# MoE down-projection rewritten as direct fp32 matmuls on the resident expert weights, with the split of the hidden activations and of w2 removed

A Trainium2 kernel in raw Bass, reviewed for correctness before it was run.

## The reference

~~~python
import numpy as np
import jax
import jax.numpy as jnp
def _softmax(x, axis=-1):
    return jax.nn.softmax(x, axis=axis)
def _gelu(x):
    return jax.nn.gelu(x, approximate=True)
def _silu(x):
    return jax.nn.silu(x)
def _sigmoid(x):
    return jax.nn.sigmoid(x)
def _layernorm(x, axis=-1, eps=1e-05):
    m = jnp.mean(x, axis=axis, keepdims=True)
    v = jnp.var(x, axis=axis, keepdims=True)
    return (x - m) / jnp.sqrt(v + eps)
def _scatter_add(tgt, idx, src, axis=0):
    return tgt.at[idx].add(src)
def _segment_sum(src, seg, n):
    return jax.ops.segment_sum(src, seg, n)
kernel_name = 'mk_macaron_d1_jaxref_r8_01b902'
def setup_inputs(seed: int=0):
    np.random.seed(seed)
    _w = jnp.asarray
    def _L0_attn_setup():
        import jax, jax.numpy as jnp
        import numpy as np
        EPS = 1e-12
        def _ln(x, g, b):
            m = x.mean(-1, keepdims=True)
            v = x.var(-1, keepdims=True)
            return (x - m) / jnp.sqrt(v + EPS) * g + b
        def _shift(x):
            return jnp.pad(x[:, :-1], ((0, 0), (1, 0), (0, 0)))
        key = jax.random.key(seed)
        ks = jax.random.split(key, 20)
        B, T, H = (4, 256, 256)
        I = 4 * H
        f32 = jnp.float32
        def gamma(k):
            return 1.0 + 0.1 * jax.random.normal(k, (H,), f32)
        def beta(k):
            return 0.1 * jax.random.normal(k, (H,), f32)
        def w(k, i, o):
            return 0.02 * jax.random.normal(k, (i, o), f32)
        return {'x': jax.random.normal(ks[0], (B, T, H), f32), 'ln1_g': gamma(ks[1]), 'ln1_b': beta(ks[2]), 'ln2_g': gamma(ks[3]), 'ln2_b': beta(ks[4]), 'tm_g': gamma(ks[5]), 'tm_b': beta(ks[6]), 'time_decay': -(0.2 + jax.random.uniform(ks[7], (H,), f32)), 'time_first': jax.random.uniform(ks[8], (H,), f32), 'Wk': w(ks[9], H, H), 'Wv': w(ks[10], H, H), 'Wr': w(ks[11], H, H), 'Wo': w(ks[12], H, H), 'bo': jnp.zeros((H,), f32), 'cm_g': gamma(ks[13]), 'cm_b': beta(ks[14]), 'Wck': w(ks[15], H, I), 'Wcv': w(ks[16], I, H), 'Wcr': w(ks[17], H, H)}
    _L0_attn_in = _L0_attn_setup()
    def _L0_ffn_setup():
        import jax, jax.numpy as jnp
        import numpy as np
        B, S, D = (2, 256, 256)
        H, KV, HD = (16, 4, 128)
        E, F, TOPK = (8, 512, 2)
        THETA = 1000000.0
        EPS = 1e-05
        def rmsnorm(x, w):
            var = jnp.mean(jnp.square(x), axis=-1, keepdims=True)
            return x * jax.lax.rsqrt(var + EPS) * w
        def rope_cos_sin(seq_len):
            inv_freq = 1.0 / THETA ** (jnp.arange(0, HD, 2, dtype=jnp.float32) / HD)
            ang = jnp.arange(seq_len, dtype=jnp.float32)[:, None] * inv_freq[None, :]
            return (jnp.cos(ang)[None, :, None, :], jnp.sin(ang)[None, :, None, :])
        def apply_rope(x, cos, sin):
            x1, x2 = jnp.split(x, 2, axis=-1)
            return jnp.concatenate([x1 * cos - x2 * sin, x2 * cos + x1 * sin], axis=-1)
        def attention(x, wq, wk, wv, wo):
            b, s, _ = x.shape
            q = (x @ wq).reshape(b, s, H, HD)
            k = (x @ wk).reshape(b, s, KV, HD)
            v = (x @ wv).reshape(b, s, KV, HD)
            cos, sin = rope_cos_sin(s)
            q = apply_rope(q, cos, sin)
            k = apply_rope(k, cos, sin)
            rep = H // KV
            k = jnp.repeat(k, rep, axis=2)
            v = jnp.repeat(v, rep, axis=2)
            scores = jnp.einsum('bqhd,bkhd->bhqk', q, k) / np.sqrt(HD)
            causal = jnp.tril(jnp.ones((s, s), dtype=bool))
            scores = jnp.where(causal[None, None], scores, jnp.finfo(scores.dtype).min)
            probs = jax.nn.softmax(scores, axis=-1)
            out = jnp.einsum('bhqk,bkhd->bqhd', probs, v).reshape(b, s, H * HD)
            return out @ wo
        def moe(x, gate_w, w1, w3, w2):
            b, s, d = x.shape
            xt = x.reshape(b * s, d)
            logits = xt @ gate_w
            topv, topi = jax.lax.top_k(logits, TOPK)
            probs = jax.nn.softmax(topv, axis=-1)
            w = jnp.zeros_like(logits)
            for kk in range(TOPK):
                w = w + jax.nn.one_hot(topi[:, kk], E, dtype=logits.dtype) * probs[:, kk:kk + 1]
            out = jnp.zeros_like(xt)
            for e in range(E):
                h = jax.nn.silu(xt @ w1[e]) * (xt @ w3[e])
                out = out + w[:, e:e + 1] * (h @ w2[e])
            return out.reshape(b, s, d)
        key = jax.random.key(seed)
        ks = jax.random.split(key, 10)
        init = lambda k, shape: jax.random.normal(k, shape, jnp.float32) * 0.02
        return {'hidden_states': jax.random.normal(ks[0], (B, S, D), jnp.float32), 'norm1_w': jnp.ones((D,), jnp.float32), 'norm2_w': jnp.ones((D,), jnp.float32), 'wq': init(ks[1], (D, H * HD)), 'wk': init(ks[2], (D, KV * HD)), 'wv': init(ks[3], (D, KV * HD)), 'wo': init(ks[4], (H * HD, D)), 'gate_w': init(ks[5], (D, E)), 'w1': init(ks[6], (E, D, F)), 'w3': init(ks[7], (E, D, F)), 'w2': init(ks[8], (E, F, D))}
    _L0_ffn_in = _L0_ffn_setup()
    _d = {'L0_attn_x': _L0_attn_in['x'], 'L0_attn_ln1_g': _L0_attn_in['ln1_g'], 'L0_attn_ln1_b': _L0_attn_in['ln1_b'], 'L0_attn_ln2_g': _L0_attn_in['ln2_g'], 'L0_attn_ln2_b': _L0_attn_in['ln2_b'], 'L0_attn_tm_g': _L0_attn_in['tm_g'], 'L0_attn_tm_b': _L0_attn_in['tm_b'], 'L0_attn_time_decay': _L0_attn_in['time_decay'], 'L0_attn_time_first': _L0_attn_in['time_first'], 'L0_attn_Wk': _L0_attn_in['Wk'], 'L0_attn_Wv': _L0_attn_in['Wv'], 'L0_attn_Wr': _L0_attn_in['Wr'], 'L0_attn_Wo': _L0_attn_in['Wo'], 'L0_attn_bo': _L0_attn_in['bo'], 'L0_attn_cm_g': _L0_attn_in['cm_g'], 'L0_attn_cm_b': _L0_attn_in['cm_b'], 'L0_attn_Wck': _L0_attn_in['Wck'], 'L0_attn_Wcv': _L0_attn_in['Wcv'], 'L0_attn_Wcr': _L0_attn_in['Wcr'], 'L0_ffn_norm1_w': _L0_ffn_in['norm1_w'], 'L0_ffn_norm2_w': _L0_ffn_in['norm2_w'], 'L0_ffn_wq': _L0_ffn_in['wq'], 'L0_ffn_wk': _L0_ffn_in['wk'], 'L0_ffn_wv': _L0_ffn_in['wv'], 'L0_ffn_wo': _L0_ffn_in['wo'], 'L0_ffn_gate_w': _L0_ffn_in['gate_w'], 'L0_ffn_w1': _L0_ffn_in['w1'], 'L0_ffn_w3': _L0_ffn_in['w3'], 'L0_ffn_w2': _L0_ffn_in['w2']}
    _x0 = _d['L0_attn_x']
    _d['L0_attn_x'] = jax.random.normal(jax.random.fold_in(jax.random.key(seed), 1), (1, 1024, 256), dtype=_x0.dtype)
    del _x0
    return _d
def reference(L0_attn_x, L0_attn_ln1_g, L0_attn_ln1_b, L0_attn_ln2_g, L0_attn_ln2_b, L0_attn_tm_g, L0_attn_tm_b, L0_attn_time_decay, L0_attn_time_first, L0_attn_Wk, L0_attn_Wv, L0_attn_Wr, L0_attn_Wo, L0_attn_bo, L0_attn_cm_g, L0_attn_cm_b, L0_attn_Wck, L0_attn_Wcv, L0_attn_Wcr, L0_ffn_norm1_w, L0_ffn_norm2_w, L0_ffn_wq, L0_ffn_wk, L0_ffn_wv, L0_ffn_wo, L0_ffn_gate_w, L0_ffn_w1, L0_ffn_w3, L0_ffn_w2):
    def _L0_attn_ref(x, ln1_g, ln1_b, ln2_g, ln2_b, tm_g, tm_b, time_decay, time_first, Wk, Wv, Wr, Wo, bo, cm_g, cm_b, Wck, Wcv, Wcr):
        import jax, jax.numpy as jnp
        import numpy as np
        EPS = 1e-12
        def _ln(x, g, b):
            m = x.mean(-1, keepdims=True)
            v = x.var(-1, keepdims=True)
            return (x - m) / jnp.sqrt(v + EPS) * g + b
        def _shift(x):
            return jnp.pad(x[:, :-1], ((0, 0), (1, 0), (0, 0)))
        B, T, H = x.shape
        x1 = _ln(x, ln1_g, ln1_b)
        xln = _ln(x1, tm_g, tm_b)
        xs = _shift(xln)
        mix = xln * time_first + xs * (1.0 - time_first)
        v = xln @ Wv
        r = jax.nn.sigmoid(mix @ Wr)
        dec = jnp.exp(time_decay[None, :] * (T - 1 - jnp.arange(T))[:, None])
        vmix = jnp.einsum('bth,th->bh', v, dec)[:, None, :]
        time_out = r * (vmix @ Wo + bo)
        x2 = x + time_out
        xc = _ln(_ln(x2, ln2_g, ln2_b), cm_g, cm_b)
        xcs = _shift(xc)
        kc = jnp.square(jax.nn.relu(xcs @ Wck))
        vc = kc @ Wcv
        rc = jax.nn.sigmoid(xc @ Wcr)
        return x2 + rc * vc
    def _L0_ffn_ref(hidden_states, norm1_w, norm2_w, wq, wk, wv, wo, gate_w, w1, w3, w2):
        import jax, jax.numpy as jnp
        import numpy as np
        B, S, D = (2, 256, 256)
        H, KV, HD = (16, 4, 128)
        E, F, TOPK = (8, 512, 2)
        THETA = 1000000.0
        EPS = 1e-05
        def rmsnorm(x, w):
            var = jnp.mean(jnp.square(x), axis=-1, keepdims=True)
            return x * jax.lax.rsqrt(var + EPS) * w
        def rope_cos_sin(seq_len):
            inv_freq = 1.0 / THETA ** (jnp.arange(0, HD, 2, dtype=jnp.float32) / HD)
            ang = jnp.arange(seq_len, dtype=jnp.float32)[:, None] * inv_freq[None, :]
            return (jnp.cos(ang)[None, :, None, :], jnp.sin(ang)[None, :, None, :])
        def apply_rope(x, cos, sin):
            x1, x2 = jnp.split(x, 2, axis=-1)
            return jnp.concatenate([x1 * cos - x2 * sin, x2 * cos + x1 * sin], axis=-1)
        def attention(x, wq, wk, wv, wo):
            b, s, _ = x.shape
            q = (x @ wq).reshape(b, s, H, HD)
            k = (x @ wk).reshape(b, s, KV, HD)
            v = (x @ wv).reshape(b, s, KV, HD)
            cos, sin = rope_cos_sin(s)
            q = apply_rope(q, cos, sin)
            k = apply_rope(k, cos, sin)
            rep = H // KV
            k = jnp.repeat(k, rep, axis=2)
            v = jnp.repeat(v, rep, axis=2)
            scores = jnp.einsum('bqhd,bkhd->bhqk', q, k) / np.sqrt(HD)
            causal = jnp.tril(jnp.ones((s, s), dtype=bool))
            scores = jnp.where(causal[None, None], scores, jnp.finfo(scores.dtype).min)
            probs = jax.nn.softmax(scores, axis=-1)
            out = jnp.einsum('bhqk,bkhd->bqhd', probs, v).reshape(b, s, H * HD)
            return out @ wo
        def moe(x, gate_w, w1, w3, w2):
            b, s, d = x.shape
            xt = x.reshape(b * s, d)
            logits = xt @ gate_w
            topv, topi = jax.lax.top_k(logits, TOPK)
            probs = jax.nn.softmax(topv, axis=-1)
            w = jnp.zeros_like(logits)
            for kk in range(TOPK):
                w = w + jax.nn.one_hot(topi[:, kk], E, dtype=logits.dtype) * probs[:, kk:kk + 1]
            out = jnp.zeros_like(xt)
            for e in range(E):
                h = jax.nn.silu(xt @ w1[e]) * (xt @ w3[e])
                out = out + w[:, e:e + 1] * (h @ w2[e])
            return out.reshape(b, s, d)
        attn_out = attention(rmsnorm(hidden_states, norm1_w), wq, wk, wv, wo)
        h = hidden_states + attn_out
        out = h + moe(rmsnorm(h, norm2_w), gate_w, w1, w3, w2)
        return out
    x = L0_attn_x
    x = x + 0.5 * _L0_ffn_ref(_layernorm(x, axis=-1), L0_ffn_norm1_w, L0_ffn_norm2_w, L0_ffn_wq, L0_ffn_wk, L0_ffn_wv, L0_ffn_wo, L0_ffn_gate_w, L0_ffn_w1, L0_ffn_w3, L0_ffn_w2)
    x = x + _L0_attn_ref(_layernorm(x, axis=-1), L0_attn_ln1_g, L0_attn_ln1_b, L0_attn_ln2_g, L0_attn_ln2_b, L0_attn_tm_g, L0_attn_tm_b, L0_attn_time_decay, L0_attn_time_first, L0_attn_Wk, L0_attn_Wv, L0_attn_Wr, L0_attn_Wo, L0_attn_bo, L0_attn_cm_g, L0_attn_cm_b, L0_attn_Wck, L0_attn_Wcv, L0_attn_Wcr)
    x = x + 0.5 * _L0_ffn_ref(_layernorm(x, axis=-1), L0_ffn_norm1_w, L0_ffn_norm2_w, L0_ffn_wq, L0_ffn_wk, L0_ffn_wv, L0_ffn_wo, L0_ffn_gate_w, L0_ffn_w1, L0_ffn_w3, L0_ffn_w2)
    return x
_drawn_inputs = setup_inputs
def setup_inputs(seed=0):
    import zlib
    import numpy as np
    out = dict(_drawn_inputs(seed))
    spreads = {'L0_attn_bo': (0.0, 0.408), 'L0_ffn_norm1_w': (1.0, 0.6), 'L0_ffn_norm2_w': (1.0, 0.6)}
    factors = {'L0_attn_ln1_g': 8.0,
     'L0_attn_ln1_b': 8.0,
     'L0_attn_ln2_g': 8.0,
     'L0_attn_ln2_b': 8.0,
     'L0_attn_tm_g': 8.0,
     'L0_attn_tm_b': 8.0,
     'L0_attn_time_decay': 7.235,
     'L0_attn_time_first': 8.0,
     'L0_attn_Wr': 8.0,
     'L0_attn_cm_g': 8.0,
     'L0_attn_cm_b': 8.0,
     'L0_attn_Wck': 3.724,
     'L0_attn_Wcv': 3.359,
     'L0_attn_Wcr': 8.0,
     'L0_ffn_wq': 8.0,
     'L0_ffn_wk': 8.0,
     'L0_ffn_wv': 4.41,
     'L0_ffn_wo': 4.472,
     'L0_ffn_gate_w': 6.514,
     'L0_ffn_w1': 5.836,
     'L0_ffn_w3': 5.73,
     'L0_ffn_w2': 5.739}
    for name, (base, spread) in spreads.items():
        noise = np.random.default_rng([zlib.crc32(name.encode()), seed]).standard_normal(out[name].shape)
        drawn = base * np.exp(spread * noise) if base else spread * noise
        out[name] = jnp.asarray(drawn.astype(out[name].dtype))
    for name, factor in factors.items():
        out[name] = (out[name] * factor).astype(out[name].dtype)
    return out
~~~

## The kernel before

This version passed the check below.

Parts that the change does not touch are left out, as marked.

~~~python
from contextlib import ExitStack
import numpy as np
import concourse.bass as bass
from concourse import mybir
F32 = mybir.dt.float32
F32R = mybir.dt.float32r
BF16 = mybir.dt.bfloat16
I32 = mybir.dt.int32
U32 = mybir.dt.uint32
ALU = mybir.AluOpType
ACT = mybir.ActivationFunctionType
AX = mybir.AxisListType
P = 128
T, D = 1024, 256
NT, DC = T // P, D // P
HEADS, KVH, HD = 16, 4, 128
REP = HEADS // KVH
E, F = 8, 512
FC = F // P
TOPK = 2
NS = (TOPK * T + E * (P - 1)) // P
RI = 1024
IC = RI // P
HALF = 512
SCALE = float(1.0 / np.sqrt(HD))
EPS, EPS_RWKV = 1e-5, 1e-12
BIG = 1e30
THETA = 1000000.0
RES = 2
TURNS = NT * (NT + 1) // 2
SOFT = NT * REP
def turns_before(i):
    return i * (i + 1) // 2
def group_order(more):
    steps = {}
    def add(engine, step, us, place, *before):
        steps[step] = (engine, us, place + DUE.get(step[0], 0.0), [x for x in before if x in steps])
    blocks = [("q1", k, DUE["q1"] + DUE["q1_each"] * k) for k in range(REP)]
# ... lines 39 to 119 left out
EARLY = 2
DUE = {"q1": -0.182, "q1_each": 0.383, "q0": 3.086, "q0_each": 0.322, "scores": -1.558, "max": 2.133, "exp": -0.895,
       "turn": -0.582, "high": 0.85, "low": 0.822, "values": 1.425, "attn_high": -0.768, "attn_low": 0.788,
       "out": -0.274, "added": 2.599, "project": -0.001, "crossed": 2.06, "straight": -2.935, "rotated": 0.513}
SLACK = {"PE": 0.15, "ACT": 0.05, "DVE": 0.15, "Pool": 0}
# ... lines 125 to 140 left out
FIRST = {
# ... lines 142 to 147 left out
C_KEY, C_THR, C_BEFORE, C_SLOT = 0, 8, 72, 136
C_TOKEN = C_SLOT + NS * E
C_ALL = C_TOKEN + NT + 1
ROW = D + 2
def constants():
# ... lines 153 to 163 left out
    small[:, C_THR:C_THR + E * E] = np.tile(P * e, E)
# ... lines 165 to 167 left out
    left = np.tile((T - 1 - np.arange(T, dtype=np.float32))[None, :], (P, 1))
# ... lines 169 to 174 left out
def macaron(nc, a, out, scratch):
    xs_dram, sum_dram, xsave_dram = scratch
    with ExitStack() as ctx:
        def sb(name, shape, dt=F32, c=ctx):
            return c.enter_context(nc.sbuf_tensor(name, shape, dt))
        def sem(name):
            return ctx.enter_context(nc.semaphore(name))
        ps = ctx.enter_context(nc.psum_tensor("ps", [P, 8, 512], F32))
        h = sb("h", [P, NT, D])
        rope = sb("rope", [P, 2, T])
        with ExitStack() as phase:
            sb("x_place", [P, NT, D], c=phase)
            xs = sb("xs", [P, 2, ROW], c=phase)
            ys = sb("ys", [P, 2, D], c=phase)
            xsT = sb("xsT", [P, 2, 2, DC, P], F32R, c=phase)
            hid = sb("hid", [P, 2, F], c=phase)
            hidT = sb("hidT", [P, 2, 2, F], F32R, c=phase)
        with ExitStack() as phase:
            sb("x_place_too", [P, NT, D], c=phase)
            kT_low0 = sb("kT_low0", [P, IC // 2, HALF], F32R, c=phase)
            kT_high = sb("kT_high", [P, IC, HALF], F32R, c=phase)
        probs = sb("probs", [P, 2, REP, T])
        flat = probs[:].rearrange("p a b t -> p (a b t)")
        x = flat[:, 0:NT * D].rearrange("p (t d) -> p t d", t=NT)
        y = flat[:, NT * D:2 * NT * D].rearrange("p (t d) -> p t d", t=NT)
        rows_out = flat[:, NT * D:NT * D + TOPK * NT * ROW].rearrange("p (k t w) -> p k t w", k=TOPK, t=NT)
        gated = flat[:, 0:2 * F].rearrange("p (b n) -> p b n", b=2)
        square = sb("square", [P, 3, P])
        ident = square[:, 0, :]
# ... lines 204 to 236 left out
        with ExitStack() as phase:
            experts = sb("experts", [P, E, 3 * DC * F], c=phase)
            w1 = experts[:, :, 0:DC * F].rearrange("p e (c n) -> p e c n", c=DC)
            w3 = experts[:, :, DC * F:2 * DC * F].rearrange("p e (c n) -> p e c n", c=DC)
            w2 = experts[:, :, 2 * DC * F:].rearrange("p e (c n) -> p e c n", c=FC)
            logits = sb("logits", [P, NT, E], c=phase)
            work = sb("work", [P, NT, E], c=phase)
# ... lines 244 to 246 left out
            key = sb("key", [P, NT], c=phase)
            wts = sb("wts", [P, 2, NT], c=phase)
            count = sb("count", [P, E], c=phase)
            cube = sb("cube", [P, NS, E], c=phase)
            tiles = sb("tiles", [P, E], c=phase)
            first = sb("first", [P, E], c=phase)
            slotf = sb("slotf", [P, 2, NT], c=phase)
            slot = sb("slot", [P, 2, NT], U32, c=phase)
            ownerf = sb("ownerf", [P, NS], c=phase)
            owner = sb("owner", [P, NS], I32, c=phase)
            with ExitStack() as tiles_phase:
                parts13 = sb("parts13", [P, 2, 2, 2 * DC * F], F32R, c=tiles_phase)
                parts2 = sb("parts2", [P, 2, 2, FC * D], F32R, c=tiles_phase)
            xT = sb("xT", [P, DC, 1 + T], c=phase)
            kT_low1 = sb("kT_low1", [P, IC // 2, HALF], F32R, c=phase)
            Wv = sb("Wv", [P, DC, D], c=phase)
            Wr = sb("Wr", [P, DC, D], c=phase)
            Wo = sb("Wo", [P, DC, D], c=phase)
            Wck = sb("Wck", [P, DC, RI], c=phase)
            Wcv = sb("Wcv", [P, IC, D], c=phase)
            Wcr = sb("Wcr", [P, DC, D], c=phase)
            rows = sb("rows", [P, 5, D], c=phase)
        with ExitStack() as phase:
            sb("resident_too", [P, RES, 3 * DC * F], c=phase)
            mixT = sb("mixT", [P, DC, T], c=phase)
# ... lines 272 to 284 left out
        leftv = flat[:, NT * D:NT * D + T]
        N1, N2, TMG, TMB, CMG, CMB, TF, TD = range(8)
        S = {}
        for name in (
            "square_in consts_in experts_in x_in cols_in blank_set blank_out pad_out qkv_in wo_in rwkv_in left_in saved x_back stored "
            "h_ready owner_ready dve_step consts_ready var_ready std_ready y_ready turned xT_ready "
            "w_split wo_split projected_qk projected_v cross_ready straight_ready rotated qk_ready v_high v_low "
            "sines_in qk_sum qk_high "
            "tokT_high scores_ready max_ready exp_done rowinv_ready pool_step "
            "turn_done probsT_high probsT_low pv_done attnT_high attnT_low squared out_ps out_added xT_clear "
            "logits_ps routing_ps routed pick_ready scattered gap_ready gap_exp "
            "rstd_ready rows_copied base_ready base_out meta_ready gate_open added sum_in_first sum_in_last "
            "xs_turned xsT_high xsT_ready up_done silu_done hid_ready hid_turned hidT_high hidT_ready down_done ys_ready "
            "w13_high w13_low w2_high w2_low "
            "mix_ready v_done decay_done decay_used vw_ready u_done r_done r_ready r_used ck_done ck_relu ck_sq "
            "rows_in shift_ready gained scaled biased kT_high kT_ready ck_split ck_split_low xT_high xT_low "
            "cv_done cv_sig cv_used x_final"
        ).split():
            S[name] = sem(name)
        xs_in = [sem("xs_in_even"), sem("xs_in_odd")]
        PAR = [(NS + 1) // 2, NS // 2]
        x_dram = a["L0_attn_x"].rearrange("a (t p) d -> p (a t) d", p=P)
        out_dram = out.rearrange("a (t p) d -> p (a t) d", p=P)
        xsave = xsave_dram.rearrange("(t p) d -> p t d", p=P)
        xs_tiles = xs_dram.rearrange("(n p) d -> p n d", p=P)
        sums = sum_dram.rearrange("(t p) d -> p t d", p=P)
# ... lines 311 to 320 left out
        ORDERS = {more: group_order(more)[0] for more in (True, False)}
        TURN_OF = [0, 4]
# ... lines 323 to 349 left out
        def _(sp):
# ... lines 351 to 368 left out
            def attention_weights(f):
                def load(g, first=False):
                    gg = f * KVH + g
                    sp.dma_start(w_in[:, :, 0:REP * HD], wq_d[:, :, bass.ds(g, 1), :]).then_inc(S["qkv_in"], 16)
                    sp.dma_start(w_in[:, :, REP * HD:REP * HD + HD], wk_d[:, :, bass.ds(g, 1), :]).then_inc(S["qkv_in"], 16)
                    sp.dma_start(w_in[:, :, REP * HD + HD:], wv_d[:, :, bass.ds(g, 1), :]).then_inc(S["qkv_in"], 16)
                    if first:
                        load_constants()
                    sp.dma_start(wo_in[:], wo_d[:, bass.ds(g, 1), :, :]).then_inc(S["wo_in"], 16)
                if f == 0:
                    load(0, True)
# ... lines 380 to 395 left out
            def load_xs(k, par):
                sp.dma_start(xs[:, par, :], xs_tiles[:, bass.ds(2 * k + par, 1), :]).then_inc(xs_in[par], 16)
            def moe(f):
                sp.wait_ge(S["out_ps"], 2 * NT * KVH * (f + 1))
# ... lines 400 to 434 left out
        def _(pool):
            pool.wait_ge(S["consts_ready"], 1)
            pool.wait_ge(S["consts_in"], 16 * 3)
            def split(g_n, dst, src, arrived, need, signal):
# ... lines 439 to 441 left out
                pool.wait_ge(S[signal], 2 * g_n + 1)
                pool.tensor_tensor(dst[:, 1], src, dst[:, 0].bitcast(F32), ALU.subtract).then_inc(S[signal], 1)
            def group(f, g, order):
                grp = Group(f, g, order)
                for what, i, k in order["Pool"]:
# ... lines 447 to 474 left out
                    pool.wait_ge(S["rotated"], 3 * r + 3)
                    pool.tensor_tensor(dst[:, 1], direct, dst[:, 0].bitcast(F32), ALU.subtract).then_inc(S["qk_ready"], 1)
                if order is ORDERS[True]:
                    pool.wait_ge(S["out_ps"], 2 * NT * (grp.gg + 1))
                    split(grp.gg + 1, w_o, wo_in[:], "wo_in", 16, "wo_split")
            def first_weights(f):
                pool.wait_ge(S["w_split"], 2 * KVH * f + 1)
                pool.tensor_tensor(w_qkv[:, 1], w_in[:], w_qkv[:, 0].bitcast(F32), ALU.subtract).then_inc(S["w_split"], 1)
            def attention(f):
                if f == 0:
                    first_weights(f)
                group(f, 0, FIRST)
                if f == 0:
                    split(f * KVH, w_o, wo_in[:], "wo_in", 16, "wo_split")
                with pool.Fori(0, KVH - 1) as g:
                    group(f, g, ORDERS[True])
                group(f, KVH - 1, ORDERS[False])
            def split_w2(f, tau, par):
                e = pool.value_load(owner[0:1, bass.ds(tau, 1)], min_val=0, max_val=E - 1)
                pool.wait_ge(S["w2_high"], NS * f + tau + 1)
                pool.tensor_tensor(parts2[:, par, 1], experts[:, bass.ds(e, 1), 2 * DC * F:], parts2[:, par, 0].bitcast(F32),
                                   ALU.subtract).then_inc(S["w2_low"], 1)
            def add_rows(f, tau, par):
                pool.wait_ge(S["ys_ready"], NS * f + tau + 1)
                if not isinstance(tau, int) or NS * f + tau > 0:
                    pool.wait_ge(S["added"], 16 * (NS * f + tau))
                    pool.wait_ge(S["gate_open"], NS * f + tau)
                pool.tensor_tensor(gatekeeper[:], ones[:, 0:1], ones[:, 0:1], ALU.mult).then_inc(S["gate_open"], 1)
                pool.indirect_dma_start(
                    out=sum_dram, out_offset=bass.IndirectOffsetOnAxis(ap=slot_token[:, par:par + 1], axis=0),
                    in_=ys[:, par, :], in_offset=None, compute_op=ALU.add).then_inc(S["added"], 16)
            def moe(f):
                pool.wait_ge(S["routed"], f + 1)
                pool.wait_ge(S["blank_out"], 16 * (f + 1))
                pool.wait_ge(S["rows_copied"], f + 1)
                for t in range(NT):
                    for k in range(TOPK):
                        pool.indirect_dma_start(
                            out=xs_dram, out_offset=bass.IndirectOffsetOnAxis(ap=slot[:, k, t:t + 1], axis=0),
                            in_=rows_out[:, k, t, :], in_offset=None).then_inc(S["scattered"], 16)
                pool.wait_ge(S["owner_ready"], f + 1)
                split_w2(f, 0, 0)
                pool.wait_ge(S["base_out"], 16 * (f + 1))
                if f == 0:
                    pool.wait_ge(S["pad_out"], 16)
                split_w2(f, 1, 1)
                add_rows(f, 0, 0)
                split_w2(f, 2, 0)
                add_rows(f, 1, 1)
                with pool.Fori(1, (NS - 1) // 2) as k:
                    split_w2(f, 2 * k + 1, 1)
                    add_rows(f, 2 * k, 0)
                    split_w2(f, 2 * k + 2, 0)
                    add_rows(f, 2 * k + 1, 1)
                add_rows(f, NS - 1, 0)
            def add_bias(k):
                for t in range(NT):
                    pool.wait_ge(S["scaled"], NT * (k // 2) + t + 1)
                    pool.tensor_tensor(y[:, t, :], y[:, t, :], rows[:, k, :], ALU.add).then_inc(S["biased"], 1)
            def rwkv():
                pool.wait_ge(S["rows_in"], 16 * 5)
                add_bias(1)
                for n, (parts, weights) in enumerate(((ck_parts, Wck), (cv_parts, Wcv), (cr_parts, Wcr))):
                    pool.wait_ge(S["ck_split"], n + 1)
                    pool.tensor_tensor(parts[:, 1], weights[:], parts[:, 0].bitcast(F32), ALU.subtract
                                       ).then_inc(S["ck_split_low"], 1)
                add_bias(3)
                pool.wait_ge(S["xT_high"], 1)
                pool.tensor_tensor(xT_parts[:, 1, :, 0:1], xT[:, :, 0:1], xT_parts[:, 0, :, 0:1].bitcast(F32), ALU.subtract
                                   ).then_inc(S["xT_low"], 1)
                for t in range(NT):
                    place = slice(1 + t * P, 1 + (t + 1) * P)
                    pool.wait_ge(S["xT_high"], t + 2)
                    pool.tensor_tensor(xT_parts[:, 1, :, place], xT[:, :, place], xT_parts[:, 0, :, place].bitcast(F32),
                                       ALU.subtract).then_inc(S["xT_low"], 1)
                first_weights(1)
                split(KVH, w_o, wo_in[:], "wo_in", 16, "wo_split")
# ... lines 552 to 557 left out
        def _(act):
# ... lines 559 to 563 left out
            def group(f, g, order):
                grp = Group(f, g, order)
                gg = grp.gg
                for what, i, k in order["ACT"]:
# ... lines 568 to 578 left out
                    if what == "qk_high":
                        (direct, _), (_, _, dst) = grp.terms((i, k)), qk_place(i, k)
                        act.wait_ge(S["qk_sum"], len(_first) * f + grp.qk[i, k] + 1)
                        act.activation(dst[:, 0], direct, ACT.Copy).then_inc(S["qk_high"], 1)
                    if what == "v_high":
                        s = grp.slot(("project", "v", i))
# ... lines 585 to 587 left out
                        act.activation(values[:, 0, 4 * i:4 * i + 4, :], ps[:, 2 * s, :].rearrange("p (t n) -> p t n", t=4),
                                       ACT.Copy).then_inc(S["v_high"], 1)
                    if what == "exp":
                        n, w, slot_n = softmax_n(gg, i, k), (i % NT + 1) * P, grp.slot(("scores", i, k))
# ... lines 592 to 596 left out
                    if what == "high":
                        m = turns_before(i) + k
                        act.wait_ge(S["turn_done"], TURNS * gg + m + 1)
                        act.activation(probsT[:, m % 3, 0, :], ps[:, 4 + m % 2, :], ACT.Copy).then_inc(S["probsT_high"], 1)
                    if what == "attn_high":
                        act.wait_ge(S["pv_done"], NT * gg + i + 1)
                        act.activation(attnT[:, i % 2, 0, :], ps[:, 6 + i % 2, :], ACT.Copy).then_inc(S["attnT_high"], 1)
            def first_weights(f):
                act.wait_ge(S["qkv_in"], 48 * (KVH * f + 1))
                act.activation(w_qkv[:, 0], w_in[:], ACT.Copy).then_inc(S["w_split"], 1)
            def attention(f):
                if f == 0:
                    first_weights(f)
                for t in range(NT):
                    act.wait_ge(S["h_ready"], NT * f + t + 1)
                    act.activation(y[:, t, :], h[:, t, :], ACT.Copy, scale=rstd[:, 1, t:t + 1]).then_inc(S["y_ready"], 1)
                if f == 0:
                    act.wait_ge(S["cols_in"], 16 * 8)
                for t in range(NT):
                    act.wait_ge(S["turned"], NT * TURN_OF[f] + t + 1)
                    for c in range(DC):
                        last = act.activation(tokT[:, 0, c, t * P:(t + 1) * P], ps[:, 4 + t % 4, c * P:(c + 1) * P],
                                              ACT.Copy, scale=cols[:, c, N1:N1 + 1])
                    last.then_inc(S["tokT_high"], 1)
                if f:
# ... lines 622 to 624 left out
                    group(f, g, ORDERS[True])
                group(f, KVH - 1, ORDERS[False])
            def expert(tau):
                return act.value_load(owner[0:1, bass.ds(tau, 1)], min_val=0, max_val=E - 1)
            def split_up(f, tau, par):
                e = expert(tau)
                if not isinstance(tau, int) or tau >= 2:
                    act.wait_ge(S["up_done"], NS * f + tau - 1)
                for k in range(2):
                    block = slice(k * DC * F, (k + 1) * DC * F)
                    act.activation(parts13[:, par, 0, block], experts[:, bass.ds(e, 1), block], ACT.Copy
                                   ).then_inc(S["w13_high"], 1)
            def split_w2(f, tau, par):
                e = expert(tau)
                if not isinstance(tau, int) or tau >= 2:
                    act.wait_ge(S["down_done"], NS * f + tau - 1)
                act.activation(parts2[:, par, 0], experts[:, bass.ds(e, 1), 2 * DC * F:], ACT.Copy).then_inc(S["w2_high"], 1)
            def take_xs(f, tau, par):
                act.wait_ge(S["xs_turned"], NS * f + tau + 1)
                for c in range(DC):
                    last = act.activation(xsT[:, par, 0, c, :], ps[:, 4 + par, c * P:(c + 1) * P], ACT.Copy,
                                          scale=cols[:, c, N2:N2 + 1])
                last.then_inc(S["xsT_high"], 1)
            def silu(f, tau, par):
                act.wait_ge(S["up_done"], NS * f + tau + 1)
                act.activation(gated[:, par, :], ps[:, 2 * par, :], ACT.Silu).then_inc(S["silu_done"], 1)
            def take_hid(f, tau, par):
                act.wait_ge(S["hid_turned"], NS * f + tau + 1)
                act.activation(hidT[:, par, 0], ps[:, 6, :], ACT.Copy).then_inc(S["hidT_high"], 1)
            def moe(f):
                sqrt()
                act.wait_ge(S["rstd_ready"], f + 1)
                for t in range(NT):
                    last = act.activation(rows_out[:, 1, t, 0:D], h[:, t, :], ACT.Copy, scale=rstd[:, 0, t:t + 1])
                last.then_inc(S["rows_copied"], 1)
                act.wait_ge(S["gap_ready"], f + 1)
                act.activation(key[:], key[:], ACT.Exp).then_inc(S["gap_exp"], 1)
                act.wait_ge(S["owner_ready"], f + 1)
                act.wait_ge(S["experts_in"], 16 * 3 * (RES + (E - RES) * (f + 1)))
                for tau in range(2):
                    split_up(f, tau, tau)
                split_w2(f, 0, 0)
                take_xs(f, 0, 0)
                def step(tau, par, after=2):
                    silu(f, tau, par)
                    if after > 0:
                        take_xs(f, tau + 1, 1 - par)
                    if after > 1:
                        split_up(f, tau + 2, par)
                    take_hid(f, tau, par)
                    if after > 0:
                        split_w2(f, tau + 1, 1 - par)
                step(0, 0)
                step(1, 1)
                step(2, 0)
                with act.Fori(1, (NS - 3) // 2) as k:
                    step(2 * k + 1, 1)
                    step(2 * k + 2, 0)
                step(NS - 2, 1, 1)
                step(NS - 1, 0, 0)
            def second_norm(n):
                act.wait_ge(S["shift_ready"], n + 1)
                for t in range(NT):
                    act.activation(y[:, t, :], y[:, t, :], ACT.Identity, scale=rstd[:, 0, t:t + 1], bias=mean[:, t:t + 1]
                                   ).then_inc(S["y_ready"], 1)
            def rwkv():
# ... lines 691 to 695 left out
                for n in range(4):
# ... lines 697 to 701 left out
                    if n < 3:
                        parts, weights = ((ck_parts, Wck), (cv_parts, Wcv), (cr_parts, Wcr))[n]
                        act.activation(parts[:, 0], weights[:], ACT.Copy).then_inc(S["ck_split"], 1)
                for n in range(NT // 2):
                    act.wait_ge(S["r_done"], n + 1)
# ... lines 707 to 710 left out
                for t in range(NT):
                    act.wait_ge(S["gained"], t + 1)
                    act.activation(y[:, t, :], y[:, t, :], ACT.Copy, scale=rstd[:, 0, t:t + 1]).then_inc(S["scaled"], 1)
                sqrt()
                second_norm(1)
                act.activation(xT_parts[:, 0, :, 0:1], xT[:, :, 0:1], ACT.Copy).then_inc(S["xT_high"], 1)
                for t in range(NT):
                    place = slice(1 + t * P, 1 + (t + 1) * P)
                    act.wait_ge(S["xT_ready"], 3 * NT + t + 1)
                    act.activation(xT_parts[:, 0, :, place], xT[:, :, place], ACT.Copy).then_inc(S["xT_high"], 1)
                for th in range(2):
                    if th:
                        first_weights(1)
                    for ic in range(IC + 1):
# ... lines 725 to 730 left out
                        if ic:
                            n -= 1
                            act.wait_ge(S["ck_sq"], n + 1)
                            if th:
                                act.wait_ge(S["cv_done"], 4)
                            act.activation(kT_high[:, ic - 1, :], relu[:, n % 4, :], ACT.Copy).then_inc(S["kT_high"], 1)
                    for t in range(4):
                        n = th * 4 + t
# ... lines 739 to 750 left out
        def _(dve):
# ... lines 752 to 800 left out
            def attention(f):
# ... lines 802 to 807 left out
                for t in range(NT):
                    dve.tensor_scalar(h[:, t, :], x[:, t, :], meanvar[:, t, 0:1], rstd[:, 0, t:t + 1],
                                      ALU.subtract, ALU.mult).then_inc(S["h_ready"], 1)
                if f == 0:
                    dve.wait_ge(S["cols_in"], 16 * 8)
# ... lines 813 to 829 left out
            def group(f, g, order):
                grp = Group(f, g, order)
                gg = grp.gg
                for what, i, k in order["DVE"]:
# ... lines 834 to 854 left out
                    if what == "v_low":
# ... lines 856 to 858 left out
                        dve.tensor_tensor(part[:, 1], ps[:, 2 * s, :].rearrange("p (t n) -> p t n", t=4),
                                          part[:, 0].bitcast(F32), ALU.subtract).then_inc(S["v_low"], 1)
                    if what == "max":
                        s, w, m = 2 * grp.slot(("scores", i, k)), (i % NT + 1) * P, (i % 2) * REP + k
# ... lines 863 to 865 left out
                    if what == "low":
                        m = turns_before(i) + k
                        dve.wait_ge(S["probsT_high"], TURNS * gg + m + 1)
                        dve.tensor_tensor(probsT[:, m % 3, 1, :], ps[:, 4 + m % 2, :], probsT[:, m % 3, 0, :].bitcast(F32),
                                          ALU.subtract).then_inc(S["probsT_low"], 1)
                    if what == "attn_low":
                        m = (i % 4) * REP
                        dve.wait_ge(S["attnT_high"], NT * gg + i + 1)
                        dve.tensor_tensor(attnT[:, i % 2, 1, :], ps[:, 6 + i % 2, :], attnT[:, i % 2, 0, :].bitcast(F32),
                                          ALU.subtract).then_inc(S["attnT_low"], 1)
                        dve.reciprocal(rowinv[:, m:m + REP], rowsum[:, m:m + REP]).then_inc(S["rowinv_ready"], 1)
                    if what == "added":
# ... lines 878 to 891 left out
            def route(f):
# ... lines 893 to 906 left out
                dve.tensor_tensor(both[:], pick[:, 0], pick[:, 1], ALU.add).then_inc(S["pick_ready"], 1)
                dve.tensor_tensor(key[:], top[:, 1, :], top[:, 0, :], ALU.subtract).then_inc(S["gap_ready"], 1)
                dve.wait_ge(S["gap_exp"], f + 1)
                link(dve.tensor_scalar(wts[:, 1, :], key[:], 1.0, 2.0, ALU.add, ALU.mult))
# ... lines 911 to 933 left out
                link(dve.tensor_reduce(ownerf[:], cube[:], AX.X, ALU.add))
                dve.tensor_scalar(owner[:], ownerf[:], float(E - 1), None, ALU.min).then_inc(S["owner_ready"], 1)
            def expert(tau):
                return dve.value_load(owner[0:1, bass.ds(tau, 1)], min_val=0, max_val=E - 1)
            def split_up(f, tau, par, e):
                for k in range(2):
                    block = slice(k * DC * F, (k + 1) * DC * F)
                    dve.wait_ge(S["w13_high"], 2 * (NS * f + tau) + k + 1)
                    dve.tensor_tensor(parts13[:, par, 1, block], experts[:, bass.ds(e, 1), block],
                                      parts13[:, par, 0, block].bitcast(F32), ALU.subtract).then_inc(S["w13_low"], 1)
            def take_xs(f, tau, par):
                dve.wait_ge(S["xsT_high"], NS * f + tau + 1)
                for c in range(DC):
                    last = dve.scalar_tensor_tensor(
                        out=xsT[:, par, 1, c, :], in0=ps[:, 4 + par, c * P:(c + 1) * P], scalar=cols[:, c, N2:N2 + 1],
                        in1=xsT[:, par, 0, c, :].bitcast(F32), op0=ALU.mult, op1=ALU.subtract)
                last.then_inc(S["xsT_ready"], 1)
            def gate_hid(f, tau, par):
                dve.wait_ge(S["silu_done"], NS * f + tau + 1)
                dve.tensor_tensor(hid[:, par, :], gated[:, par, :], ps[:, 2 * par + 1, :], ALU.mult).then_inc(S["hid_ready"], 1)
            def take_hid(f, tau, par):
                dve.wait_ge(S["hidT_high"], NS * f + tau + 1)
                dve.tensor_tensor(hidT[:, par, 1], ps[:, 6, :], hidT[:, par, 0].bitcast(F32), ALU.subtract
                                  ).then_inc(S["hidT_ready"], 1)
            def take_ys(f, tau, par):
                dve.wait_ge(S["down_done"], NS * f + tau + 1)
                dve.tensor_scalar(ys[:, par, :], ps[:, 7, 0:D], slot_weight[:, par:par + 1], None, ALU.mult
                                  ).then_inc(S["ys_ready"], 1)
            def take_meta(f, tau, par):
                if not isinstance(tau, int) or tau >= 2:
                    dve.wait_ge(S["added"], 16 * (NS * f + tau - 1))
                dve.tensor_copy(slot_weight[:, par:par + 1], xs[:, par, D + 1:D + 2])
                dve.tensor_copy(slot_token[:, par:par + 1], xs[:, par, D:D + 1]).then_inc(S["meta_ready"], 1)
            def moe(f):
                dve.wait_ge(S["squared"], NT * (f + 1))
                dve.tensor_scalar(var[:, 0, :], var[:, 1, :], EPS, None, ALU.add).then_inc(S["var_ready"], 1)
# ... lines 970 to 985 left out
                for tau in range(2):
                    split_up(f, tau, tau, expert(tau))
                take_xs(f, 0, 0)
                def step(tau, par, after=2):
                    if after > 1:
                        e = expert(tau + 2)
                    gate_hid(f, tau, par)
                    if after > 0:
                        take_xs(f, tau + 1, 1 - par)
                    if not isinstance(tau, int) or tau > 0:
                        take_ys(f, tau - 1, 1 - par)
                    take_meta(f, tau, par)
                    if after > 1:
                        split_up(f, tau + 2, par, e)
                    take_hid(f, tau, par)
                step(0, 0)
                step(1, 1)
                step(2, 0)
                with dve.Fori(1, (NS - 3) // 2) as k:
                    step(2 * k + 1, 1)
                    step(2 * k + 2, 0)
                step(NS - 2, 1, 1)
                step(NS - 1, 0, 0)
                take_ys(f, NS - 1, 0)
                if f == 0:
                    dve.memset(xT[:, :, 0:1], 0.0)
                if f == 0:
# ... lines 1013 to 1030 left out
            def rwkv():
# ... lines 1032 to 1071 left out
                def second_gain(t):
                    dve.scalar_tensor_tensor(out=y[:, t, :], in0=h[:, t, :], scalar=meanvar[:, t, 0:1], in1=rows[:, 2, :],
                                             op0=ALU.subtract, op1=ALU.mult).then_inc(S["gained"], 1)
                biased_moments(1, second_gain)
                take_turned(CMG, CMB)
# ... lines 1077 to 1105 left out
        def _(pe):
# ... lines 1107 to 1122 left out
            def attention(f):
# ... lines 1124 to 1128 left out
                group(f, KVH - 1, ORDERS[False])
            def products(dst, lhsT, rhs, start, stop):
                pe.matmul(dst, lhsT[0], rhs[0], start=start, stop=False)
                pe.matmul(dst, lhsT[1], rhs[0], start=False, stop=False)
# ... lines 1133 to 1136 left out
            def group(f, g, order):
# ... lines 1138 to 1140 left out
                for step in order["PE"]:
# ... lines 1142 to 1153 left out
                    if what == "project" and i == "v":
                        if k == 0:
                            pe.wait_ge(S["w_split"], 2 * (gg + (2 if order is not FIRST else 1)))
                        for t in range(4 * k, 4 * k + 4):
                            dst = ps[:, 2 * s, (t % 4) * HD:(t % 4 + 1) * HD]
# ... lines 1159 to 1162 left out
                    elif what == "project":
                        pe.wait_ge(S["w_split"], 2 * (gg + (1 if i == "q1" or order is FIRST else 2)))
                        col, half, _ = qk_place(i, k)
                        for c in range(DC):
# ... lines 1167 to 1218 left out
            def turn_xs(f, tau, par, k):
                pe.wait_ge(xs_in[par], 16 * (PAR[par] * f + k + 1))
                for c in range(DC):
                    last = pe.transpose(ps[:, 4 + par, c * P:(c + 1) * P], xs[:, par, c * P:(c + 1) * P], ident)
                last.then_inc(S["xs_turned"], 1)
            def up(f, tau, par):
                pe.wait_ge(S["xsT_ready"], NS * f + tau + 1)
                for k in range(2):
                    pe.wait_ge(S["w13_low"], 2 * (NS * f + tau) + k + 1)
                    for c in range(DC):
                        block = slice((k * DC + c) * F, (k * DC + c + 1) * F)
                        last = products(ps[:, 2 * par + k, :], [xsT[:, par, part, c, :] for part in range(2)],
                                        [parts13[:, par, part, block] for part in range(2)], c == 0, c == DC - 1)
                last.then_inc(S["up_done"], 1)
            def turn_hid(f, tau, par):
                pe.wait_ge(S["hid_ready"], NS * f + tau + 1)
                for c in range(FC):
                    last = pe.transpose(ps[:, 6, c * P:(c + 1) * P], hid[:, par, c * P:(c + 1) * P], ident)
                last.then_inc(S["hid_turned"], 1)
            def down(f, tau, par):
                pe.wait_ge(S["hidT_ready"], NS * f + tau + 1)
                pe.wait_ge(S["w2_low"], NS * f + tau + 1)
                if not (isinstance(tau, int) and NS * f + tau == 0):
                    pe.wait_ge(S["ys_ready"], NS * f + tau)
                for c in range(FC):
                    last = products(ps[:, 7, 0:D], [hidT[:, par, part, c * P:(c + 1) * P] for part in range(2)],
                                    [parts2[:, par, part, c * D:(c + 1) * D] for part in range(2)], c == 0, c == FC - 1)
                last.then_inc(S["down_done"], 1)
            def moe(f):
                def gate_logits(t):
                    pe.wait_ge(S["xT_ready"], NT * n_turn[0] + t + 1)
                    for c in range(DC):
                        last = pe.matmul(ps[:, 0, t * E:(t + 1) * E], tokens(c, t), gate[:, c, :],
                                         start=(c == 0), stop=(c == DC - 1))
                    if t == NT - 1:
                        last.then_inc(S["logits_ps"], 1)
                for t in range(NT):
                    turn_token(t, rows_out[:, 0])
                    if t:
# ... lines 1258 to 1346 left out
_INS = ["L0_attn_x", "L0_attn_ln1_g", "L0_attn_ln1_b", "L0_attn_ln2_g", "L0_attn_ln2_b", "L0_attn_tm_g",
# ... lines 1348 to 1351 left out
def kernel(**inputs):
# ... lines 1353 to 1358 left out
    for name, value in given.items():
        v = np.ascontiguousarray(value)
        arrays[f"in_{name}_dram"] = v
        args[name] = nc.dram_tensor(f"in_{name}_dram", v.shape, mybir.dt.from_np(v.dtype), kind="ExternalInput").ap()
    out = nc.dram_tensor("out_dram", (1, T, D), F32, kind="ExternalOutput").ap()
    scratch = (nc.dram_tensor("xs_dram", (NS * P, ROW), F32, kind="Internal").ap(),
               nc.dram_tensor("sum_dram", (T + P, D), F32, kind="Internal").ap(),
               nc.dram_tensor("xsave_dram", (T, D), F32, kind="Internal").ap())
# ... lines 1367 to 1370 left out
~~~

## The change

The down projection of each expert tile previously multiplied split high and low float32r parts of the hidden activations and of w2, which kept ACT, Pool and DVE busy preparing those parts. This version keeps the transposed hidden tile as plain fp32 and lets TensorE read the chosen expert's w2 straight from `experts`, through a register that it loads from `owner`. The `parts2` buffer, both `split_w2` helpers, DVE's `take_hid` and three semaphores go away. Each tile then needs four accumulating fp32 matmuls and far less preparation on the other engines.

~~~diff
--- before.py
+++ after.py
@@ -187,9 +187,9 @@
             xs = sb("xs", [P, 2, ROW], c=phase)
             ys = sb("ys", [P, 2, D], c=phase)
             xsT = sb("xsT", [P, 2, 2, DC, P], F32R, c=phase)
             hid = sb("hid", [P, 2, F], c=phase)
-            hidT = sb("hidT", [P, 2, 2, F], F32R, c=phase)
+            hidT = sb("hidT", [P, 2, F], c=phase)
         with ExitStack() as phase:
             sb("x_place_too", [P, NT, D], c=phase)
             kT_low0 = sb("kT_low0", [P, IC // 2, HALF], F32R, c=phase)
             kT_high = sb("kT_high", [P, IC, HALF], F32R, c=phase)
@@ -255,9 +255,8 @@
             ownerf = sb("ownerf", [P, NS], c=phase)
             owner = sb("owner", [P, NS], I32, c=phase)
             with ExitStack() as tiles_phase:
                 parts13 = sb("parts13", [P, 2, 2, 2 * DC * F], F32R, c=tiles_phase)
-                parts2 = sb("parts2", [P, 2, 2, FC * D], F32R, c=tiles_phase)
             xT = sb("xT", [P, DC, 1 + T], c=phase)
             kT_low1 = sb("kT_low1", [P, IC // 2, HALF], F32R, c=phase)
             Wv = sb("Wv", [P, DC, D], c=phase)
             Wr = sb("Wr", [P, DC, D], c=phase)
@@ -293,10 +292,10 @@
             "tokT_high scores_ready max_ready exp_done rowinv_ready pool_step "
             "turn_done probsT_high probsT_low pv_done attnT_high attnT_low squared out_ps out_added xT_clear "
             "logits_ps routing_ps routed pick_ready scattered gap_ready gap_exp "
             "rstd_ready rows_copied base_ready base_out meta_ready gate_open added sum_in_first sum_in_last "
-            "xs_turned xsT_high xsT_ready up_done silu_done hid_ready hid_turned hidT_high hidT_ready down_done ys_ready "
-            "w13_high w13_low w2_high w2_low "
+            "xs_turned xsT_high xsT_ready up_done silu_done hid_ready hid_turned hidT_ready down_done ys_ready "
+            "w13_high w13_low "
             "mix_ready v_done decay_done decay_used vw_ready u_done r_done r_ready r_used ck_done ck_relu ck_sq "
             "rows_in shift_ready gained scaled biased kT_high kT_ready ck_split ck_split_low xT_high xT_low "
             "cv_done cv_sig cv_used x_final"
         ).split():
@@ -488,13 +487,8 @@
                     split(f * KVH, w_o, wo_in[:], "wo_in", 16, "wo_split")
                 with pool.Fori(0, KVH - 1) as g:
                     group(f, g, ORDERS[True])
                 group(f, KVH - 1, ORDERS[False])
-            def split_w2(f, tau, par):
-                e = pool.value_load(owner[0:1, bass.ds(tau, 1)], min_val=0, max_val=E - 1)
-                pool.wait_ge(S["w2_high"], NS * f + tau + 1)
-                pool.tensor_tensor(parts2[:, par, 1], experts[:, bass.ds(e, 1), 2 * DC * F:], parts2[:, par, 0].bitcast(F32),
-                                   ALU.subtract).then_inc(S["w2_low"], 1)
             def add_rows(f, tau, par):
                 pool.wait_ge(S["ys_ready"], NS * f + tau + 1)
                 if not isinstance(tau, int) or NS * f + tau > 0:
                     pool.wait_ge(S["added"], 16 * (NS * f + tau))
@@ -512,20 +506,15 @@
                         pool.indirect_dma_start(
                             out=xs_dram, out_offset=bass.IndirectOffsetOnAxis(ap=slot[:, k, t:t + 1], axis=0),
                             in_=rows_out[:, k, t, :], in_offset=None).then_inc(S["scattered"], 16)
                 pool.wait_ge(S["owner_ready"], f + 1)
-                split_w2(f, 0, 0)
                 pool.wait_ge(S["base_out"], 16 * (f + 1))
                 if f == 0:
                     pool.wait_ge(S["pad_out"], 16)
-                split_w2(f, 1, 1)
                 add_rows(f, 0, 0)
-                split_w2(f, 2, 0)
                 add_rows(f, 1, 1)
                 with pool.Fori(1, (NS - 1) // 2) as k:
-                    split_w2(f, 2 * k + 1, 1)
                     add_rows(f, 2 * k, 0)
-                    split_w2(f, 2 * k + 2, 0)
                     add_rows(f, 2 * k + 1, 1)
                 add_rows(f, NS - 1, 0)
             def add_bias(k):
                 for t in range(NT):
@@ -633,13 +622,8 @@
                 for k in range(2):
                     block = slice(k * DC * F, (k + 1) * DC * F)
                     act.activation(parts13[:, par, 0, block], experts[:, bass.ds(e, 1), block], ACT.Copy
                                    ).then_inc(S["w13_high"], 1)
-            def split_w2(f, tau, par):
-                e = expert(tau)
-                if not isinstance(tau, int) or tau >= 2:
-                    act.wait_ge(S["down_done"], NS * f + tau - 1)
-                act.activation(parts2[:, par, 0], experts[:, bass.ds(e, 1), 2 * DC * F:], ACT.Copy).then_inc(S["w2_high"], 1)
             def take_xs(f, tau, par):
                 act.wait_ge(S["xs_turned"], NS * f + tau + 1)
                 for c in range(DC):
                     last = act.activation(xsT[:, par, 0, c, :], ps[:, 4 + par, c * P:(c + 1) * P], ACT.Copy,
@@ -649,9 +633,9 @@
                 act.wait_ge(S["up_done"], NS * f + tau + 1)
                 act.activation(gated[:, par, :], ps[:, 2 * par, :], ACT.Silu).then_inc(S["silu_done"], 1)
             def take_hid(f, tau, par):
                 act.wait_ge(S["hid_turned"], NS * f + tau + 1)
-                act.activation(hidT[:, par, 0], ps[:, 6, :], ACT.Copy).then_inc(S["hidT_high"], 1)
+                act.activation(hidT[:, par], ps[:, 6, :], ACT.Copy).then_inc(S["hidT_ready"], 1)
             def moe(f):
                 sqrt()
                 act.wait_ge(S["rstd_ready"], f + 1)
                 for t in range(NT):
@@ -662,19 +646,16 @@
                 act.wait_ge(S["owner_ready"], f + 1)
                 act.wait_ge(S["experts_in"], 16 * 3 * (RES + (E - RES) * (f + 1)))
                 for tau in range(2):
                     split_up(f, tau, tau)
-                split_w2(f, 0, 0)
                 take_xs(f, 0, 0)
                 def step(tau, par, after=2):
                     silu(f, tau, par)
                     if after > 0:
                         take_xs(f, tau + 1, 1 - par)
                     if after > 1:
                         split_up(f, tau + 2, par)
                     take_hid(f, tau, par)
-                    if after > 0:
-                        split_w2(f, tau + 1, 1 - par)
                 step(0, 0)
                 step(1, 1)
                 step(2, 0)
                 with act.Fori(1, (NS - 3) // 2) as k:
@@ -950,12 +931,8 @@
                 last.then_inc(S["xsT_ready"], 1)
             def gate_hid(f, tau, par):
                 dve.wait_ge(S["silu_done"], NS * f + tau + 1)
                 dve.tensor_tensor(hid[:, par, :], gated[:, par, :], ps[:, 2 * par + 1, :], ALU.mult).then_inc(S["hid_ready"], 1)
-            def take_hid(f, tau, par):
-                dve.wait_ge(S["hidT_high"], NS * f + tau + 1)
-                dve.tensor_tensor(hidT[:, par, 1], ps[:, 6, :], hidT[:, par, 0].bitcast(F32), ALU.subtract
-                                  ).then_inc(S["hidT_ready"], 1)
             def take_ys(f, tau, par):
                 dve.wait_ge(S["down_done"], NS * f + tau + 1)
                 dve.tensor_scalar(ys[:, par, :], ps[:, 7, 0:D], slot_weight[:, par:par + 1], None, ALU.mult
                                   ).then_inc(S["ys_ready"], 1)
@@ -996,9 +973,8 @@
                         take_ys(f, tau - 1, 1 - par)
                     take_meta(f, tau, par)
                     if after > 1:
                         split_up(f, tau + 2, par, e)
-                    take_hid(f, tau, par)
                 step(0, 0)
                 step(1, 1)
                 step(2, 0)
                 with dve.Fori(1, (NS - 3) // 2) as k:
@@ -1235,15 +1211,16 @@
                 for c in range(FC):
                     last = pe.transpose(ps[:, 6, c * P:(c + 1) * P], hid[:, par, c * P:(c + 1) * P], ident)
                 last.then_inc(S["hid_turned"], 1)
             def down(f, tau, par):
+                e = pe.value_load(owner[0:1, bass.ds(tau, 1)], min_val=0, max_val=E - 1)
                 pe.wait_ge(S["hidT_ready"], NS * f + tau + 1)
-                pe.wait_ge(S["w2_low"], NS * f + tau + 1)
                 if not (isinstance(tau, int) and NS * f + tau == 0):
                     pe.wait_ge(S["ys_ready"], NS * f + tau)
                 for c in range(FC):
-                    last = products(ps[:, 7, 0:D], [hidT[:, par, part, c * P:(c + 1) * P] for part in range(2)],
-                                    [parts2[:, par, part, c * D:(c + 1) * D] for part in range(2)], c == 0, c == FC - 1)
+                    place = slice(2 * DC * F + c * D, 2 * DC * F + (c + 1) * D)
+                    last = pe.matmul(ps[:, 7, 0:D], hidT[:, par, c * P:(c + 1) * P], experts[:, bass.ds(e, 1), place],
+                                     start=(c == 0), stop=(c == FC - 1))
                 last.then_inc(S["down_done"], 1)
             def moe(f):
                 def gate_logits(t):
                     pe.wait_ge(S["xT_ready"], NT * n_turn[0] + t + 1)
~~~

## The check

The check is the build for the chip, then a run in the instruction-level simulator with its race detector on. The run must end, and the outputs must be finite and agree with the reference within bounds. The ways it can end:

A. it passes
B. a data race: two accesses to the same memory (SBUF, PSUM or DRAM) that nothing orders, a PSUM bank conflict among them
C. a semaphore race: a wait that different increments can meet, or an increment or clear that is not ordered with a wait and can change what the wait sees
D. deadlock or hang: instructions wait on each other for ever, whether the build finds the cycle, the simulator stops, or the run times out
E. NaN or inf turns up in an output or on the way
F. wrong values: finite, but they differ from the reference by more than the check allows
G. a read of memory that was never written or still holds another tile's data, or an access out of bounds
H. the build refuses the kernel: no space, an operand or instruction that the hardware rules do not allow, or a check of the builder such as low-precision accumulation
I. the chip stops the program with an error

## The review, before the run

**Layout.** `hidT` is the last tensor of its overlay phase, and `parts2` was the last of `tiles_phase`. Shrinking one and dropping the other therefore moves no other address. SBUF use only falls.

**hidT.** ACT writes `hidT[:, par]` and PE reads it in `down`.
- RAW: `hidT_ready` now has ACT as its only incrementer, NS = 23 per pass, against the wait `NS * f + tau + 1`.
- Reuse two tiles later: ACT lost its `down_done` wait. A path remains: `down_done(tau)`, `take_ys(tau)` on DVE, `gate_hid(tau+2)`, `hid_ready`, `turn_hid(tau+2)`, `hid_turned`, `take_hid(tau+2)`. Safe.

**PSUM bank 6.** Only ACT reads it now. `turn_hid(tau+1)` waits for `hid_ready(tau+1)`, which follows `silu_done(tau+1)`. ACT issues that silu after `take_hid(tau)`. Safe.

**Bank 7.** The `ys_ready` wait is kept, and start/stop cover c = 0..3. Safe.

**hid and gated.** DVE's rewrite of `hid[par]` follows `silu_done(tau+2)`, which ACT signals after waiting for `hid_turned(tau)`. `gated` is ordered through `hid_ready` and `hid_turned`. Safe.

**experts and owner on PE.**
- `up` waits for `w13_low`, which descends from ACT's `experts_in` and `owner_ready` waits, so both reads are ordered after the writes.
- The last read precedes `down_done`, which DVE awaits before the tail of the pass.

**Build.** Both operands are fp32. The rhs is `[P, 1, D]` against a `[P, D]` output, a mismatch ACT and Pool already accepted with the same `bass.ds(e, 1)`. A register-offset moving operand on PE is new among the lines shown, so a small refusal risk remains.

**Numerics.** Plain fp32 products should be no worse than the split.

**DVE after `take_hid` is gone.** This place deserves the least trust. `take_meta(tau)` writes `slot_weight[:, par:par + 1]` with no increment of its own. `take_ys(tau)` reads it as a per-partition scalar on the same engine.

DVE program order alone does not make that safe. The Trainium skill's "VectorE: DVE Perf Modes" page says the drain between ops does not protect a same-engine read-after-write, and names a `[P,1]` scalar operand. The kernel behaves accordingly: `route` wraps dependent ops in `link(...)`, and Pool waits for its own `gate_open` before rewriting `gatekeeper`.

In the old version `take_hid` ran after `take_meta`. The chain was its `hidT_ready` increment, PE `down(tau)`, `down_done(tau)`, then `take_ys(tau)`. Now ACT increments `hidT_ready`, and the order in which DVE wrote the weight no longer reaches PE that way.

Most trips keep another path. `meta_ready` presumably frees the xs slot for SP's load of tile tau+2. That load leads to `xs_turned(tau+2)`, `xsT_high(tau+2)`, and the wait in `take_xs(tau+2)`, which precedes `take_ys(tau)`. This needs tau+2 ≤ 22.

The tail has no such load:
- tau = 22: `step(NS - 1, 0, 0)` runs `gate_hid(22)`, `take_ys(21)`, `take_meta(22)`, and then `take_ys(f, NS - 1, 0)` follows directly. `down(22)` waits for `hidT_ready` (ACT, descending from `gate_hid(22)`) and for `ys_ready` (from `take_ys(21)`). Both DVE events precede `take_meta(22)`. So `down_done(22)` says nothing about the write of `slot_weight[:, 0:1]`, and only the `slot_token` copy stands between write and read.
- tau = 21: also uncovered unless PE runs `turn_hid(22)` before `down(21)`.

On silicon the intervening copy may hide this, as the same page reports that one op in between removed the stale read. A race detector that follows semaphores should still report the pair. It would occur at the end of the first MoE pass.

**slot_token.** Pool reads it after `ys_ready(tau)`, a later in-order DVE completion. Safe.

**Deadlock.** No wait was added, the waits on the three removed semaphores went with them, `hidT_ready` is now raised by ACT, and the order of the remaining waits is unchanged.

Chances: A 18%, B 66%, C 2%, D 2%, E 1%, F 1%, G 2%, H 7%, I 1%.

Forecast: B

## The result

The version failed with a data race.

~~~text
RaceCondition: Single-core race (core 0)
READ(slot_weight) without proper synchronization with prior op WRITE(slot_weight) which is DVE instruction #828, but this READ is only synchronized with DVE instructions through #827.
Prior Instruction I-4512 : DVE TensorCopy wait:S[added]>=320 out=[dt.float32@slot_weight_set+1:[[2, 128], [1, 1]]] in=[dt.float32@xs_set+515:[[516, 128], [1, 1]]] 
Current Instruction I-4517 : DVE TensorScalarPtr wait:S[down_done]>=22 out=[dt.float32@ys_set+256:[[512, 128], [1, 256]]] in=[dt.float32@ps_set+3584:[[4096, 128], [1, 256]], dt.float32@slot_weight_set+1:[[2, 128], [1, 1]]] op0=AluOpType.mult reverse0=False op1=AluOpType.bypass reverse1=False apply_transpose=False is_tensor_scalar_addr=False is_scalar_tensor_tensor=False is_tensor_tensor_scan=False negate_second_output=False  update:S[ys_ready]++1
~~~

## The repair

A later version passed the same check. Against the failing version:

~~~diff
--- before.py
+++ after.py
@@ -928,18 +928,19 @@
                     last = dve.scalar_tensor_tensor(
                         out=xsT[:, par, 1, c, :], in0=ps[:, 4 + par, c * P:(c + 1) * P], scalar=cols[:, c, N2:N2 + 1],
                         in1=xsT[:, par, 0, c, :].bitcast(F32), op0=ALU.mult, op1=ALU.subtract)
                 last.then_inc(S["xsT_ready"], 1)
             def gate_hid(f, tau, par):
                 dve.wait_ge(S["silu_done"], NS * f + tau + 1)
                 dve.tensor_tensor(hid[:, par, :], gated[:, par, :], ps[:, 2 * par + 1, :], ALU.mult).then_inc(S["hid_ready"], 1)
             def take_ys(f, tau, par):
                 dve.wait_ge(S["down_done"], NS * f + tau + 1)
+                dve.wait_ge(S["meta_ready"], NS * f + tau + 1)
                 dve.tensor_scalar(ys[:, par, :], ps[:, 7, 0:D], slot_weight[:, par:par + 1], None, ALU.mult
                                   ).then_inc(S["ys_ready"], 1)
             def take_meta(f, tau, par):
                 if not isinstance(tau, int) or tau >= 2:
                     dve.wait_ge(S["added"], 16 * (NS * f + tau - 1))
                 dve.tensor_copy(slot_weight[:, par:par + 1], xs[:, par, D + 1:D + 2])
                 dve.tensor_copy(slot_token[:, par:par + 1], xs[:, par, D:D + 1]).then_inc(S["meta_ready"], 1)
             def moe(f):
                 dve.wait_ge(S["squared"], NT * (f + 1))
~~~

## Why

**The fault.** The change deletes DVE's `take_hid`, and with it a DVE increment, issued after `take_meta(tau)`, that PE waited for in `down(tau)`. Nothing then orders two DVE instructions in the tail: the copy `dve.tensor_copy(slot_weight[:, par:par + 1], xs[:, par, D + 1:D + 2])` in `take_meta`, and the `tensor_scalar` in `take_ys` that takes `slot_weight[:, par:par + 1]` as its per-partition scalar.

**Which tile.** NS = (2·1024 + 8·127)//128 = 23.
- The write waits for `S[added]>=320`. `take_meta` waits for `16 * (NS * f + tau - 1)`, so with f = 0, tau − 1 = 20 and tau = 21.
- The read waits for `S[down_done]>=22`, which is tau + 1 for the same tile.
- The offset `slot_weight_set+1` is par 1, as in `step(NS - 2, 1, 1)`.

**Order of events on DVE.** `step(21)` runs `gate_hid(21)`, `take_xs(22)`, `take_ys(20)`, `take_meta(21)`. `step(22)` runs `gate_hid(22)`, `take_ys(21)`.

The only wait in `take_ys(21)` is on `down_done`. DVE's earlier waits, in the lines shown, lead back to nothing later than `take_ys(20)`; beyond them it knows what PE knew when it ran `down(21)`:
- `hidT_ready` ≥ 22 now comes from ACT. It descends from `gate_hid(21)`.
- `ys_ready` ≥ 21 comes from `take_ys(20)`.

The latest DVE event among these is `take_ys(20)`. In code order it stands directly before the weight copy. That fits "only synchronized with DVE instructions through #827" against a write that is #828. Reading #827 as `take_ys(20)` is an inference from the code order.

**Why the old version passed.** There, `take_hid(21)` ran on DVE after `take_meta(21)` and raised `hidT_ready`. PE waited for that in `down(21)`, so `down_done` carried the copy's completion back to DVE.

**Why earlier tiles raised nothing.** The likely path is `meta_ready(tau)`, then SP's load of tile tau+2 into the same `xs` slot, then `xs_turned`, `xsT_high`, and the wait in `take_xs(tau+2)`, which precedes `take_ys(tau)`. Tile 21 is the first with no tile tau+2. SP's wait is in lines left out, so this path is not confirmed.

**The repair.** Its single added line is `dve.wait_ge(S["meta_ready"], NS * f + tau + 1)` in `take_ys`. `take_meta` raises `meta_ready` once per tile, on the `slot_token` copy, which follows the weight copy in DVE's queue. In the lines shown nothing else raises it, so the value NS·f + tau + 1 marks the completion of tile tau's `slot_token` copy, with the weight copy before it in the same in-order queue.

Every `take_ys(tau)` comes after `take_meta(tau)` in DVE's program: in `step(tau + 1)`, or after `step(NS - 1, 0, 0)`. The wait therefore cannot block itself.

This is a true semaphore order between write and read, so it is a cure and not a silencing of the check. It does not depend on which route PE or SP takes, and it covers every tile. The diff has no other line. The fp32 matmuls, the PE register load from `owner` and the removed buffers stay as they were and pass.

**Not settled.**
- By the code tile 22 has the same gap: `take_meta(22)` is followed at once by `take_ys(f, NS - 1, 0)`, and the two waits in `down(22)` lead back to earlier DVE events. The message names only tile 21.
- PE's order in `moe` is left out. The message implies that `down(21)` did not follow a wait on `hid_ready` for tile 22, since `gate_hid(22)` is later than the write.

## On a chip

Probably little harm, though this was not run on a chip. The Trainium skill's page "VectorE: DVE Perf Modes" reports that a `[P,1]` scalar is read stale when its reader directly follows its writer without a semaphore, and that one intervening DVE op removes this; by the code the `slot_token` copy always intervenes, and for tile 21 `gate_hid(22)` as well. That is a measurement and no guarantee; a stale read would scale one tile's rows by another tile's weights.

## The review in hindsight

The forecast was right in both letter and cause. The deciding step was to ask what else the deleted `take_hid` had ordered: "the order in which DVE wrote the weight no longer reaches PE that way." The review then looked for a substitute path tile by tile. It found one that "needs tau+2 ≤ 22", which isolates the last two tiles.

Its worked case was tau = 22, while the tool stopped at tau = 21. The review gave that tile as "also uncovered unless PE runs `turn_hid(22)` before `down(21)`". PE's order there lies in left-out lines, so the condition was fair, and the message settles it as uncovered. The same arithmetic that it spelled out for tile 22 (`ys_ready` from the previous `take_ys` as the latest DVE event) fits the reported #827 against #828.

Its "small refusal risk" for the register-offset moving operand did not come true: the build went through and the simulator ran.

## What to carry to other kernels

When an instruction is deleted or its semaphore increment moves to another engine, list everything the old increment proved by program order, including earlier instructions on that engine whose results have no increment of their own. A write and a later read of the same bytes on the same DVE queue still need a wait or an explicit drain between them, above all when the value is a `[P,1]` scalar operand. Check the last trips of a pipelined loop on their own, because a path that runs through the load of tile tau+2 ends two tiles early. A direct wait on a semaphore that DVE raises after the write, as `meta_ready` in the repair, does not depend on such detours.
